# A change to a kernel

A Trainium2 kernel in raw Bass. Each change is traced through the code before it is run; then its result is given, and at the end why.

## The inputs

From the reference program:

~~~python
kernel_name = 'mk_gnn_preln_d2_gnn_r8_b52c8a'
~~~

The reference program's inputs, by name, type and shape:

~~~text
x: float32 [6250, 128]
src: int32 [106250]
dst: int32 [106250]
edge_attr_128: float32 [106250, 128]
edge_weight: float32 [106250]
L0_gnn_W_msg: float32 [384, 128]
L0_gnn_W_self: float32 [128, 128]
L1_gnn_W1_l: float32 [128, 128]
L1_gnn_b1_l: float32 [128]
L1_gnn_W1_r: float32 [128, 128]
L1_gnn_W2_l: float32 [128, 128]
L1_gnn_b2_l: float32 [128]
L1_gnn_W2_r: float32 [128, 128]
~~~

## The kernel

This version passes the check below. Parts that the changes do not touch are left out, as marked.

~~~python
from contextlib import ExitStack
import concourse.bass as bass
from concourse import mybir
P = 128
NODES, EDGES, FEATS = 6250, 106250, 128
BLOCKS = -(-NODES // P)
USED = BLOCKS * P
TILES = 13
CHUNK = P * TILES
CHUNKS = -(-EDGES // CHUNK)
LINE = CHUNKS * TILES
ACC = (BLOCKS + 1) * P
PAD_NODE = ACC - 1
EPS = 1e-5
UNROLL = 7
STEPS = BLOCKS // UNROLL
GROUP = 10
GCOLS = GROUP * BLOCKS
GROUPS = 10
HALF = GROUPS // 2
HNODES = HALF * GROUP
# ... lines 22 to 33 stand in the diff
    f32, i32, f16 = mybir.dt.float32, mybir.dt.int32, mybir.dt.float16
    ALU = mybir.AluOpType
    ACT = mybir.ActivationFunctionType
    AX = mybir.AxisListType
# ... lines 38 to 46 left out
    table_v = [t.rearrange("(t p) f -> p t f", p=P) for t in table]
# ... lines 48 to 52 left out
    with ctx:
        def sb(name, shape, dt=f32):
            return ctx.enter_context(nc.sbuf_tensor(name, shape, dt))
        def ps(name, width=512):
            return ctx.enter_context(nc.psum_tensor(name, [P, width], f32))
# ... lines 58 to 72 stand in the diff
        tiles_at = [region[:, 2 * ACC + n * TILES * FEATS:2 * ACC + (n + 1) * TILES * FEATS] for n in range(5)]
        rows = [tiles_at[b].rearrange("p (j f) -> p j f", j=TILES) for b in range(2)]
        attr = [tiles_at[2 + b].rearrange("p (j f) -> p j f", j=TILES) for b in range(2)]
# ... lines 76 to 82 stand in the diff
        dst_parts = [region[:, GATHERED + h * STAGED:GATHERED + (h + 1) * STAGED].bitcast(f16) for h in range(2)]
        dst_all = region[:, 4 * LINE:5 * LINE].bitcast(i32).rearrange("p (c j) -> p c j", j=TILES)
        junk = [region[:, (5 + n) * LINE:(6 + n) * LINE] for n in range(2)]
# ... lines 86 to 99 left out
        base_f, top_f = early(CHUNKS, f32, 1), early(CHUNKS, f32, 1)
# ... lines 101 to 107 stand in the diff
            return ghot_all[:, at:at + GCOLS], ghot_all[:, at + GCOLS:at + GW]
        def residue_hots(half):
            at = half * HALF * GTILES * GW
# ... lines 111 to 120 left out
        ident = sb("ident", [P, P])
        ones = sb("ones", [P, P])
        eps_col = sb("eps_col", [P, 1])
# ... lines 124 to 133 left out
        inv_deg = sb("inv_deg", [P, BLOCKS])
        unsorted = sb("unsorted", [P, 1])
        span = sb("span", [CHUNKS, 2])
# ... lines 137 to 144 stand in the diff
        top_col = sb("top_col", [P, 1])
        top_one = sb("top_one", [1, 1])
        top_bits = sb("top_bits", [P, 1], i32)
        scale_bits = sb("scale_bits", [P, 1], i32)
        unscale = sb("unscale", [P, 1])
        mark = sb("mark", [1, 1])
        pool_turn = sb("pool_turn", [P, 1])
        psA, psE, psN = ps("psA"), ps("psE"), ps("psN")
# ... lines 153 to 159 stand in the diff
        all_in = sem("all_in")
# ... lines 161 to 164 left out
        pads_made = sem("pads_made")
# ... lines 166 to 172 stand in the diff
        windows = sem("windows")
# ... lines 174 to 181 left out
        stats_ready = [sem(f"stats_ready{p}") for p in range(2)]
        var_ready = [sem(f"var_ready{p}") for p in range(2)]
        std_ready = [sem(f"std_ready{p}") for p in range(2)]
        norm_ready = [sem(f"norm_ready{p}") for p in range(2)]
        h_ready = [sem(f"h_ready{p}") for p in range(3)]
        h_turned = [sem(f"h_turned{p}") for p in range(3)]
        hT_ready = [sem(f"hT_ready{p}") for p in range(3)]
        table_out = [sem(f"table_out{p}") for p in range(3)]
# ... lines 190 to 204 left out
        counts_out = [sem(f"counts_out{h}") for h in range(2)]
        halves_hi = [sem(f"halves_hi{p}") for p in range(3)]
        halves_lo = [sem(f"halves_lo{p}") for p in range(3)]
        ring_in = [[sem(f"ring_in{p}{r}") for r in range(2)] for p in range(3)]
        super_done = [sem(f"super_done{p}") for p in range(3)]
        super_read = [sem(f"super_read{p}") for p in range(3)]
        top_v, top_t = sem("top_v"), sem("top_t")
        sums_ready = [sem(f"sums_ready{p}") for p in range(3)]
        mixed = [sem(f"mixed{p}") for p in range(3)]
# ... lines 214 to 219 stand in the diff
        block = ctx.enter_context(nc.Block())
        def row(t3, t):
            return t3[:, bass.ds(t, 1), :].rearrange("p a f -> p (a f)")
        def load_records(engine, b, c, ks):
            for k in ks:
                first = engine.value_load(below_row[0:1, bass.ds(c * GROUPS + k, 1)], min_val=0, max_val=EDGES)
                engine.dma_start(grec[b][:, k, :, :].rearrange("p h r -> p (h r)"),
                                 record[bass.ds(first * 2, GEDGES * 2)].rearrange("(p n) -> p n", p=P)).then_inc(grec_in[b], 16)
        def pairs(engine, step, last=True):
# ... lines 229 to 234 left out
        def _(sp):
# ... lines 236 to 268 left out
            def step(i, first, last):
                for b in range(2):
                    c = i * 2 + b
                    if not (last and b == 1):
                        if not (first and b == 0):
                            sp.wait_ge(ghot_ready, c * GHOTS)
                        load_records(sp, 1 - b, c + 1, range(HALF))
                    if not last:
                        sp.wait_ge(rows_in[0][b], i * (16 * TILES) + 16 * TILES)
                        load_sources(0, b, c + 2)
                        sp.wait_ge(rows_used[0], c + 1)
                        load_chunk(0, b, c + 2)
            pairs(sp, step)
            fast = sp.value_load(fast_row[0:1, 0:1], min_val=0, max_val=1)
            with sp.If(fast):
                for p in (1, 2):
# ... lines 285 to 297 stand in the diff
                            sp.wait_ge(super_done[p], i * 2 + (r + 1))
                            load_counts(r, i * 2 + (r + 2))
            with sp.Else():
                for h in range(2):
                    sp.wait_ge(counts_out[h], 16 * CHUNKS)
                for p in (1, 2):
                    sp.wait_ge(mixed[0], BLOCKS)
                    sp.wait_ge(rows_used[p - 1], CHUNKS)
                    for b in range(2):
# ... lines 307 to 322 stand in the diff
            pool.iota(block_first_i[:, :], pattern=[[P, BLOCKS]], base=0, channel_multiplier=0).then_inc(consts, 1)
            pool.iota(group_first_i[:, :], pattern=[[GCOLS, GROUPS]], base=0, channel_multiplier=0).then_inc(consts, 1)
            pool.iota(chunk_first_i[:, :], pattern=[[GCOLS * GROUPS, CHUNKS]], base=0, channel_multiplier=0).then_inc(consts, 1)
            pool.iota(below_next[:, 0:1], pattern=[[0, 1]], base=0, channel_multiplier=1).then_inc(consts, 1)
            pool.memset(ones[:, :], 1.0).then_inc(consts, 1)
            pool.memset(eps_col[:, :], EPS).then_inc(consts, 1)
            pool.memset(pad_rec[:, :], float(PAD_NODE * BLOCKS)).then_inc(pads_made, 1)
# ... lines 330 to 343 left out
            def gather(p):
                pool.wait_ge(table_out[p], 16)
                pool.memset(pool_turn[:, :], 0.0).then_inc(turns[p], 1)
                def step(i, first, last):
                    for b in range(2):
                        pool.wait_ge(turns[p], i * 2 + (b + 1))
                        pool.wait_ge(src_in[p][b], i * 16 + 16)
                        if not first:
                            pool.wait_ge(rows_used[p], i * 2 + (b - 1))
                        pool.tensor_tensor(pool_turn[:, :], eps_col[:, :], eps_col[:, :], ALU.add).then_inc(turns[p], 1)
                        for j in range(TILES):
                            pool.indirect_dma_start(
                                out=rows[b][:, j, :], out_offset=None, in_=table[p][:, :],
                                in_offset=bass.IndirectOffsetOnAxis(ap=src_i[b][:, j:j + 1], axis=0),
                            ).then_inc(rows_in[p][b], 16)
# ... lines 359 to 362 left out
            fast = pool.value_load(fast_row[0:1, 0:1], min_val=0, max_val=1)
            with pool.If(fast):
                pass
# ... lines 366 to 371 stand in the diff
                    gather(p)
# ... lines 373 to 388 stand in the diff
                if t > 1:
                    act.wait_ge(line_read[1], t // 2)
                nc.scalar.activation(junk[1], psW[1][:, 0:LINE], ACT.Sign, bias=node_neg[:, t:t + 1], scale=-1.0,
                                     accum_out=in_line[:, t:t + 1])
                nc.scalar.activation(line_no[:, t:t + 1], psW[1][:, LINE:LINE + 1], ACT.Copy).then_inc(line_read[1], 1)
            act.wait_ge(fast_ready, 1)
            def step(i, first, last):
                for b in range(2):
                    c = i * 2 + b
                    if not (last and b == 1):
                        if not (first and b == 0):
                            act.wait_ge(ghot_ready, c * GHOTS)
                        load_records(act, 1 - b, c + 1, range(HALF, GROUPS))
                    for k in range(GROUPS):
                        h, at = k // HALF, k % HALF * GROUP
                        if k % HALF == 0 and not (first and b == 0):
                            act.wait_ge(counts_out[h], c * 16)
                        act.wait_ge(counted, c * GROUPS + (k + 1))
                        nc.scalar.activation(staged[h][:, :, at:at + GROUP], psB[k % 5][:, 0:GCOLS].rearrange("p (d a) -> p a d", a=BLOCKS),
                                             ACT.Copy).then_inc(staged_n, 1)
                        if k % HALF == HALF - 1:
                            act.wait_ge(staged_n, c * GROUPS + (k + 1))
# ... lines 411 to 449 stand in the diff
            pe.wait_ge(span_v, 2)
            nc.tensor.transpose(psS[0:CHUNKS, 0:P], dst_min[:, :], ident[:, :]).then_inc(span_t, 1)
            nc.tensor.transpose(psS[0:CHUNKS, P:2 * P], dst_max[:, :], ident[:, :]).then_inc(span_t, 1)
            pe.wait_ge(span_v, 4)
            for n in range(2):
                nc.tensor.matmul(psS[0:1, n * CHUNKS:(n + 1) * CHUNKS], span[:, n:n + 1], ident[0:CHUNKS, 0:CHUNKS],
# ... lines 456 to 475 stand in the diff
                                done = nc.tensor.matmul(to, ones[0:1, :], bias_row[0:1, p - 1, :], start=first, stop=last)
                            else:
# ... lines 478 to 484 stand in the diff
                if t % UNROLL == 0:
# ... lines 486 to 488 left out
                for lo, hi in ((0, 512), (512, LINE + 1)):
                    for n in range(2):
                        last = nc.tensor.matmul(psW[t % 2][:, lo:hi], row_pick[:, t, :], dst_parts[n][:, lo:hi],
                                                start=(n == 0), stop=(n == 1))
                last.then_inc(lined, 1)
            pe.wait_ge(test_v, 1)
            nc.tensor.transpose(psS[0:1, 0:P], unsorted[:, :], ident[:, :]).then_inc(test_t, 1)
# ... lines 496 to 506 left out
            def segment_sums(p):
                wins = pe.alloc_register(f"pe_wins{p}")
                pe.reg_mov(wins, 0)
                def step(i, first, last):
                    for b in range(2):
                        c = i * 2 + b
                        more = pe.value_load(more_row[0:1, bass.ds(c, 1)], min_val=0, max_val=BLOCKS)
                        def window():
                            pe.reg_add(wins, wins, 1)
                            count = pe.snap(wins, min_val=1, max_val=CHUNKS * BLOCKS)
                            pe.wait_ge(rows_in[p][b], (i + 1) * (16 * TILES))
                            if p == 0:
                                pe.wait_ge(attr_in[b], (i + 1) * 16)
                            pe.wait_ge(hot_ready[p], count)
                            return sum_window(p, b)
                        with pe.If(more):
                            with pe.Fori(0, more) as w:
                                window()[1].then_inc(win_done[p], 1)
                        used, summed = window()
                        if p == 0:
                            used.then_inc(rows_used[p], 1)
                        summed.then_inc(win_done[p], 1)
                        if p == 0:
                            for k in range(GROUPS):
                                if not (first and b == 0 and k < 5):
                                    pe.wait_ge(staged_n, c * GROUPS + (k - 4))
                                for h in range(GTILES):
                                    pe.wait_ge(ghot_ready, c * GHOTS + (k // HALF + 1 + k * GTILES + h + 1))
                                    keys, residues = ghot(k, h)
                                    done = nc.tensor.matmul(psB[k % 5][:, 0:GCOLS], residues, keys, start=(h == 0), stop=(h == GTILES - 1))
                                done.then_inc(counted, 1)
                pairs(pe, step, last=False)
# ... lines 539 to 577 stand in the diff
            def settle(instruction):
# ... lines 579 to 596 stand in the diff
            nc.vector.tensor_scalar(work_b, src_line, P - 1, None, ALU.bitwise_and).then_inc(parts_i, 1)
            nc.vector.tensor_scalar(part_i[0], dst_line, -P, None, ALU.bitwise_and).then_inc(parts_i, 1)
            nc.vector.tensor_scalar(part_i[1], dst_line, P - 1, None, ALU.bitwise_and).then_inc(parts_i, 1)
            dve.wait_ge(parts_a, 1)
            nc.vector.scalar_tensor_tensor(out=record_sb[:, :, 0], in0=dst_line, scalar=float(BLOCKS), in1=work_a,
                                           op0=ALU.mult, op1=ALU.add).then_inc(record_made, 1)
            nc.vector.tensor_copy(line_first[:, 0:1], dst_line[:, 0:1]).then_inc(lines_f, 1)
            nc.vector.tensor_copy(line_first[:, 1:2], next_line[:, LINE - 1:LINE]).then_inc(lines_f, 1)
# ... lines 605 to 615 stand in the diff
            dve.wait_ge(span_t, 4)
            nc.vector.tensor_copy(base_f[:, :], psS[0:1, 0:CHUNKS]).then_inc(span_v, 1)
            nc.vector.tensor_scalar(top_f[:, :], psS[0:1, CHUNKS:2 * CHUNKS], float(NODES - 1), None, ALU.min).then_inc(span_v, 1)
# ... lines 619 to 625 left out
            nc.vector.tensor_copy(base_bc[:, :], psS[:, 0:CHUNKS]).then_inc(windows, 1)
# ... lines 627 to 634 left out
            nc.vector.tensor_scalar(node_neg[:, :], node_f[:, :], -0.5, None, ALU.add).then_inc(picks_base, 1)
            def pick(s):
                lo = s * UNROLL
# ... lines 638 to 640 left out
                settle(nc.vector.tensor_tensor(pick_other, cols, line_hi[:, lo:lo + UNROLL].unsqueeze(2).to_broadcast(bc), ALU.is_le))
                nc.vector.tensor_tensor(row_pick[:, lo:lo + UNROLL, :], pick_work, pick_other, ALU.mult).then_inc(picks, 1)
            for s in range(STEPS):
# ... lines 644 to 655 stand in the diff
                    dve.wait_ge(line_read[0], t // 2)
                nc.vector.tensor_scalar(junk[0], psW[0][:, 0:LINE], node_f[:, t:t + 1], None, ALU.is_lt, ALU.add,
                                        accum_out=in_line[:, t:t + 1])
# ... lines 659 to 664 left out
            nc.vector.tensor_scalar(below_i[:, :], in_line[:, :], float(EDGES), None, ALU.min).then_inc(tests_ready, 1)
# ... lines 666 to 736 left out
            def count_groups(i, b, first):
# ... lines 738 to 743 left out
                for half in range(2):
# ... lines 745 to 751 left out
                    for k in ks:
                        for h in range(GTILES):
                            nc.vector.tensor_scalar(ghot(k, h)[0], iota_h[:, 0:GCOLS], gkey[b][:, k, h:h + 1], None,
                                                    ALU.is_equal).then_inc(ghot_ready, 1)
            dve.wait_ge(table_out[0], 16)
# ... lines 757 to 802 stand in the diff
                dve.wait_ge(slow_self, 1)
                nc.vector.reciprocal(accN[:, 0:USED], accN[:, 0:USED]).then_inc(slow_self, 1)
# ... lines 805 to 844 stand in the diff
# ... lines 845 to 869 left out
~~~

## The check

Each version is built for the chip and then run in the instruction-level simulator with its race detector on. The run must end, and the outputs must be finite and agree with the reference within bounds. A version can fail by a data race, a semaphore race, a deadlock, NaN or inf, wrong values, a read of memory that it has not written, or a refusal by the build. The simulator fills memory that was never written with NaN and refuses most reads of bytes that still belong to an earlier tile.

## Change 1, to the kernel above

~~~diff
--- before.py
+++ after.py
@@ -22,12 +22,14 @@
 GTILES = 2
 GEDGES = GTILES * P
 HALVES = 2 * CHUNKS
-SUPER = 8
+SUPER = 9
 SNODES = SUPER * HNODES
-SUPERS = HALVES // SUPER
+SUPERS = 2 * STEPS
+SEGMENTS = ((0, 2), (2, 4), (4, 6), (6, 7))
 SCALE_1 = 2048.0
 assert STEPS * UNROLL == BLOCKS and CHUNKS % 2 == 0 and CHUNKS * GROUPS * GROUP >= NODES
-assert GCOLS <= 512 and SUPERS * SUPER == HALVES and SUPERS % 2 == 0 and SCALE_1 * P ** 0.5 < 65504
+assert GCOLS <= 512 and SUPERS * SUPER <= HALVES and SUPERS * SNODES >= NODES and SCALE_1 * P ** 0.5 < 65504
+assert 2 * SNODES >= UNROLL * P and SUPERS * SNODES <= ACC
 W_I, W_J, W_E, W_SELF, W1_L, W1_R, W2_L, W2_R = range(8)
 FAST_1, FAST_2 = 0, 1
 def gnn_program(nc, x, src, dst, edge_attr, edge_weight, weights, biases, out):
@@ -58,15 +60,15 @@
         def sem(name):
             return ctx.enter_context(nc.semaphore(name))
         x_sb = sb("x_sb", [P, BLOCKS, FEATS])
-        h_wide = sb("h_wide", [P, UNROLL + BLOCKS, FEATS])
-        h_sb = h_wide[:, UNROLL:UNROLL + BLOCKS, :]
-        halves = h_wide[:, 0:BLOCKS, :].rearrange("p t f -> p (t f)").bitcast(f16).rearrange("p (t h f) -> p t h f", t=BLOCKS, h=2)
+        h_sb = sb("h_sb", [P, BLOCKS, FEATS])
+        halves = h_sb[:, :, :].rearrange("p t f -> p (t f)").bitcast(f16).rearrange("p (t h f) -> p t h f", t=BLOCKS, h=2)
         hT = sb("hT", [P, USED])
         accA = sb("accA", [P, ACC])
+        z_sb = accA[:, 0:USED].rearrange("p (t f) -> p t f", f=FEATS)
         GATHERED = 2 * ACC + 5 * TILES * FEATS
         STAGED = BLOCKS * HNODES // 2
         RING = SUPER * BLOCKS * HNODES // 2
-        REGION = max(GATHERED + 2 * STAGED, 2 * RING)
+        REGION = max(GATHERED + 2 * STAGED, 2 * ACC + RING)
         region = sb("region", [P, REGION])
         accE = region[:, 0:ACC]
         accN = region[:, ACC:2 * ACC]
@@ -76,7 +78,8 @@
         onehot = tiles_at[4].rearrange("p (j f) -> p j f", j=TILES)
         staged = [region[:, GATHERED + h * STAGED:GATHERED + (h + 1) * STAGED].bitcast(f16)
                   .rearrange("p (a d) -> p a d", a=BLOCKS) for h in range(2)]
-        ring = [region[:, r * RING:(r + 1) * RING].bitcast(f16) for r in range(2)]
+        assert RING <= 2 * ACC
+        ring = [region[:, at:at + RING].bitcast(f16) for at in (2 * ACC, 0)]
         src_line, dst_line, next_line, work_a, work_b = (t[:, 0:LINE].bitcast(i32) for t in tiles_at[:5])
         record_sb = region[:, 0:2 * LINE].rearrange("p (q r) -> p q r", r=2)
         part_i = [region[:, (2 + n) * LINE:(3 + n) * LINE].bitcast(i32) for n in range(2)]
@@ -101,7 +104,7 @@
         below_i, below_next = early(BLOCKS, i32), early(BLOCKS, i32)
         GW = GCOLS + P
         GHOTS = GROUPS * GTILES + 2
-        ghot_all = h_wide[:, :, :].rearrange("p t f -> p (t f)").bitcast(f16)
+        ghot_all = h_sb[:, :, :].rearrange("p t f -> p (t f)").bitcast(f16)
         assert GROUPS * GTILES * GW <= 2 * BLOCKS * FEATS
         def ghot(k, h):
             at = (k * GTILES + h) * GW
@@ -137,8 +140,9 @@
         base_row = sb("base_row", [1, CHUNKS + 1], i32)
         more_row = sb("more_row", [1, CHUNKS + 1], i32)
         base_bc = sb("base_bc", [P, CHUNKS])
-        stats = hT[:, 0:6 * BLOCKS].rearrange("p (t s) -> p t s", s=6)
-        meanvar = hT[:, 6 * BLOCKS:8 * BLOCKS].rearrange("p (t s) -> p t s", s=2)
+        stats = sb("stats", [P, BLOCKS, 6])
+        meanvar = sb("meanvar", [P, BLOCKS, 2])
+        top_parts = sb("top_parts", [P, len(SEGMENTS)])
         std = sb("std", [P, BLOCKS])
         rstd = sb("rstd", [P, BLOCKS])
         shift = sb("shift", [P, BLOCKS])
@@ -153,7 +157,10 @@
         psW = [ps(f"psW{n}", 1024) for n in range(2)]
         psS = ps("psS")
         psB = [psW[n // 2][:, n % 2 * 512:n % 2 * 512 + 512] for n in range(4)] + [psS[:, :]]
-        bank = psB[0:4] + [psA[:, :], psE[:, :], psN[:, :]]
+        mix_bank = psB[0:4]
+        turn_bank = {0: [psA[:, :], psE[:, :], psN[:, :]], 1: [psN[:, :], psS[:, :]], 2: [psN[:, :], psS[:, :]]}
+        def bank_users(banks, t):
+            return next((u + 1 for u in range(t - 1, -1, -1) if u % UNROLL % len(banks) == t % UNROLL % len(banks)), 0)
         scaled = scale_bits[:, :].bitcast(f32)
         const_in = sem("const_in")
         line_in = sem("line_in")
@@ -166,7 +173,6 @@
         record_made = sem("record_made")
         parts_a, lines_f, picks_base = sem("parts_a"), sem("lines_f"), sem("picks_base")
         unsorted_ready, test_v = sem("unsorted_ready"), sem("test_v")
-        mix_part = {p: sem(f"mix_part{p}") for p in (1, 2)}
         slow_self = sem("slow_self")
         record_out = sem("record_out")
         span_v, span_t = sem("span_v"), sem("span_t")
@@ -214,6 +220,7 @@
         mix_read = [sem(f"mix_read{p}") for p in range(3)]
         soft_max = sem("soft_max")
         soft_exp = sem("soft_exp")
+        soft_shift = sem("soft_shift")
         soft_ln = sem("soft_ln")
         out_ready = sem("out_ready")
         out_done = sem("out_done")
@@ -285,13 +292,13 @@
                     def load_counts(r, s):
                         sp.dma_start(ring[r].rearrange("p (c n) -> p c n", c=SUPER),
                                      counts[bass.ds(s * SUPER, SUPER), :, :].rearrange("c p n -> p c n")).then_inc(ring_in[p][r], 16)
-                    if p == 1:
-                        for h in range(2):
-                            sp.wait_ge(counts_out[h], 16 * CHUNKS)
-                        sp.wait_ge(mixed[0], BLOCKS)
-                    else:
-                        sp.wait_ge(super_done[1], SUPERS)
                     for r in range(2):
+                        if p == 1:
+                            for h in range(2):
+                                sp.wait_ge(counts_out[h], 16 * CHUNKS)
+                            sp.wait_ge((sums_ready, mixed)[r][0], (1, BLOCKS)[r])
+                        else:
+                            sp.wait_ge(super_done[1], SUPERS - 1 + r)
                         load_counts(r, r)
                     with sp.Fori(0, SUPERS // 2 - 1) as i:
                         for r in range(2):
@@ -307,16 +314,18 @@
                         load_sources(p, b, b)
                         load_chunk(p, b, b)
                     sp.wait_ge(h_ready[p], BLOCKS)
-                    sp.dma_start(table_v[p], h_sb[:, :, :]).then_inc(table_out[p], 16)
+                    sp.dma_start(table_v[p], z_sb).then_inc(table_out[p], 16)
                     with sp.Fori(0, CHUNKS // 2 - 1) as i:
                         for b in range(2):
                             sp.wait_ge(rows_in[p][b], i * (16 * TILES) + 16 * TILES)
                             load_sources(p, b, i * 2 + (b + 2))
                             sp.wait_ge(rows_used[p], i * 2 + (b + 1))
                             load_chunk(p, b, i * 2 + (b + 2))
-            sp.wait_ge(out_ready, BLOCKS)
-            sp.dma_start(out.rearrange("(t p) f -> p t f", p=P), h_sb[:, :, :]).then_inc(out_done, 16)
-            sp.wait_ge(out_done, 16)
+            with sp.Fori(0, STEPS) as i:
+                sp.wait_ge(out_ready, i * UNROLL + UNROLL)
+                sp.dma_start(out.rearrange("(t p) f -> p t f", p=P)[:, bass.ds(i * UNROLL, UNROLL), :],
+                             z_sb[:, bass.ds(i * UNROLL, UNROLL), :]).then_inc(out_done, 16)
+            sp.wait_ge(out_done, 16 * STEPS)
         @block.gpsimd
         def _(pool):
             pool.iota(iota_i[:, :], pattern=[[1, 512]], base=0, channel_multiplier=0).then_inc(consts, 1)
@@ -366,6 +375,10 @@
             with pool.Else():
                 for p in (1, 2):
                     pool.wait_ge(mixed[p - 1], BLOCKS)
+                    pool.wait_ge(table_out[p], 16)
+                    pool.wait_ge(h_turned[p], BLOCKS)
+                    if p == 1:
+                        pool.wait_ge(halves_lo[1], STEPS)
                     pool.memset(accA[:, :], 0.0).then_inc(acc_zero[p], 1)
                     if p == 1:
                         pool.memset(accN, 0.0).then_inc(acc_zero[p], 1)
@@ -373,16 +386,30 @@
         @block.scalar
         def _(act):
             act.wait_ge(consts, 13)
-            def norm(p):
-                act.wait_ge(var_ready[p], BLOCKS)
-                nc.scalar.activation(std[:, :], meanvar[:, :, 1], ACT.Sqrt, bias=eps_col[:, 0:1]).then_inc(std_ready[p], 1)
-                act.wait_ge(norm_ready[p], 1)
-                with act.Fori(0, STEPS) as i:
+            def norm(p, to):
+                def deviations(i):
+                    act.wait_ge(var_ready[p], i * UNROLL + UNROLL)
+                    at = bass.ds(i * UNROLL, UNROLL)
+                    nc.scalar.activation(std[:, at], meanvar[:, at, 1], ACT.Sqrt, bias=eps_col[:, 0:1]).then_inc(std_ready[p], 1)
+                def rows_of(i):
+                    act.wait_ge(norm_ready[p], i + 1)
                     for k in range(UNROLL):
                         t = i * UNROLL + k
-                        nc.scalar.activation(row(h_sb, t), row(x_sb, t), ACT.Relu, bias=shift[:, bass.ds(t, 1)],
+                        nc.scalar.activation(row(to, t), row(x_sb, t), ACT.Relu, bias=shift[:, bass.ds(t, 1)],
                                              scale=rstd[:, bass.ds(t, 1)]).then_inc(h_ready[p], 1)
-            norm(0)
+                    if p == 1:
+                        high_half(1, i)
+                deviations(0)
+                with act.Fori(1, STEPS) as i:
+                    deviations(i)
+                    rows_of(i - 1)
+                rows_of(STEPS - 1)
+            def high_half(p, i):
+                at = bass.ds(i * UNROLL, UNROLL)
+                act.wait_ge(h_ready[p], i * UNROLL + UNROLL)
+                nc.scalar.activation(halves[:, at, 0, :], z_sb[:, at, :], ACT.Copy,
+                                     scale=SCALE_1 if p == 1 else scaled[:, 0:1]).then_inc(halves_hi[p], 1)
+            norm(0, h_sb)
             act.wait_ge(picks_base, 1)
             for t in range(1, BLOCKS, 2):
                 act.wait_ge(lined, t + 1)
@@ -411,39 +438,26 @@
                             act.dma_start(counts[bass.ds(c * 2 + h, 1), :, :].rearrange("a p n -> p (a n)"),
                                           staged[h].rearrange("p a d -> p (a d)")).then_inc(counts_out[h], 16)
             pairs(act, step)
-            norm(1)
+            norm(1, z_sb)
             fast = act.value_load(fast_row[0:1, 0:1], min_val=0, max_val=1)
-            def high_halves(p):
-                def step(i, first):
-                    for k in range(UNROLL):
-                        t = i * UNROLL + k
-                        act.wait_ge(h_ready[p], t + 1)
-                        if not first:
-                            act.wait_ge(h_turned[p], t - (UNROLL - 1))
-                            act.wait_ge(halves_lo[p], t - (UNROLL - 1))
-                        nc.scalar.activation(halves[:, bass.ds(t, 1), 0, :].rearrange("p a f -> p (a f)"), row(h_sb, t), ACT.Copy,
-                                             scale=SCALE_1 if p == 1 else scaled[:, 0:1]).then_inc(halves_hi[p], 1)
-                step(0, True)
-                with act.Fori(1, STEPS) as i:
-                    step(i, False)
-            with act.If(fast):
-                high_halves(1)
             with act.Fori(0, STEPS) as i:
                 for k in range(UNROLL):
                     t = i * UNROLL + k
                     act.wait_ge(mix_read[1], t + 1)
-                    nc.scalar.activation(row(h_sb, t), row(h_sb, t), ACT.Relu).then_inc(h_ready[2], 1)
+                    nc.scalar.activation(row(z_sb, t), row(z_sb, t), ACT.Relu).then_inc(h_ready[2], 1)
             with act.If(fast):
-                act.wait_ge(top_v, 6)
-                high_halves(2)
-            act.wait_ge(soft_max, 1)
-            with act.Fori(0, STEPS) as i:
-                for k in range(UNROLL):
-                    t = i * UNROLL + k
-                    nc.scalar.activation(region[:, bass.ds(t * P, P)], row(h_sb, t), ACT.Exp,
-                                         bias=shift[:, bass.ds(t, 1)], accum_out=rstd[:, bass.ds(t, 1)]).then_inc(soft_exp, 1)
-            act.wait_ge(soft_exp, BLOCKS)
-            nc.scalar.activation(std[:, :], rstd[:, :], ACT.Ln).then_inc(soft_ln, 1)
+                act.wait_ge(top_v, 6 + len(SEGMENTS))
+                with act.Fori(0, STEPS) as i:
+                    high_half(2, i)
+            for n, (lo, hi) in enumerate(SEGMENTS):
+                act.wait_ge(soft_max, n + 1)
+                with act.Fori(lo, hi) as i:
+                    for k in range(UNROLL):
+                        t = i * UNROLL + k
+                        nc.scalar.activation(hT[:, bass.ds(t * P, P)], row(z_sb, t), ACT.Exp,
+                                             bias=shift[:, bass.ds(t, 1)], accum_out=rstd[:, bass.ds(t, 1)]).then_inc(soft_exp, 1)
+                act.wait_ge(soft_exp, hi * UNROLL)
+                nc.scalar.activation(std[:, lo * UNROLL:hi * UNROLL], rstd[:, lo * UNROLL:hi * UNROLL], ACT.Ln).then_inc(soft_ln, 1)
         @block.tensor
         def _(pe):
             pe.wait_ge(consts, 13)
@@ -456,20 +470,21 @@
                                  start=True, stop=True).then_inc(span_t, 1)
             pe.wait_ge(span_v, 6)
             nc.tensor.matmul(psS[:, 0:CHUNKS], ones[0:1, :], base_f[0:1, :], start=True, stop=True).then_inc(span_t, 1)
-            def turn(p):
-                for t in range(BLOCKS):
+            def turn(p, lo, hi):
+                for t in range(lo * UNROLL, hi * UNROLL):
                     pe.wait_ge(h_ready[p], t + 1)
-                    if t >= UNROLL:
-                        pe.wait_ge(hT_ready[p], t - UNROLL + 1)
-                    nc.tensor.transpose(bank[t % UNROLL][:, 0:P], h_sb[:, t, :], ident[:, :]).then_inc(h_turned[p], 1)
-            def mix(p):
+                    if bank_users(turn_bank[p], t):
+                        pe.wait_ge(hT_ready[p], bank_users(turn_bank[p], t))
+                    nc.tensor.transpose(turn_bank[p][t % UNROLL % len(turn_bank[p])][:, 0:P], (h_sb if p == 0 else z_sb)[:, t, :],
+                                        ident[:, :]).then_inc(h_turned[p], 1)
+            def mix(p, lo, hi):
                 groups = {0: (((accN, W_I), (accA, W_J), (accE, W_E), (hT, W_SELF)),),
                           1: (((accA, W1_L),), ((hT, W1_R), None)), 2: (((accA, W2_L),), ((hT, W2_R), None))}[p]
-                for t in range(BLOCKS):
-                    if t >= UNROLL:
-                        pe.wait_ge(mix_read[p], t - UNROLL + 1)
+                for t in range(lo * UNROLL, hi * UNROLL):
+                    if bank_users(mix_bank, t):
+                        pe.wait_ge(mix_read[p], bank_users(mix_bank, t))
                     for g, terms in enumerate(groups):
-                        to = bank[t % UNROLL][:, g * FEATS:(g + 1) * FEATS]
+                        to = mix_bank[t % UNROLL % len(mix_bank)][:, g * FEATS:(g + 1) * FEATS]
                         for n, term in enumerate(terms):
                             first, last = n == 0, n == len(terms) - 1
                             if term is None:
@@ -478,7 +493,7 @@
                                 done = nc.tensor.matmul(to, term[0][:, t * P:(t + 1) * P], w_sb[:, term[1], :], start=first, stop=last)
                     done.then_inc(mixed[p], 1)
             pe.wait_ge(const_in, 48)
-            turn(0)
+            turn(0, 0, STEPS)
             pe.wait_ge(hT_ready[0], BLOCKS)
             pe.wait_ge(parts_f, 4)
             for t in range(BLOCKS):
@@ -539,39 +554,52 @@
             segment_sums(0)
             pe.wait_ge(sums_ready[0], 1)
             pe.wait_ge(staged_n, CHUNKS * GROUPS)
-            mix(0)
+            for s in range(STEPS + 2):
+                if s < STEPS:
+                    mix(0, s, s + 1)
+                if s >= 2:
+                    turn(1, s - 2, s - 1)
+            pe.wait_ge(mix_read[0], BLOCKS)
+            pe.wait_ge(hT_ready[1], BLOCKS)
             fast = pe.value_load(fast_row[0:1, 0:1], min_val=0, max_val=1)
-            for p in (1, 2):
-                if p == 2:
-                    pe.wait_ge(mix_read[1], BLOCKS)
-                turn(p)
-                pe.wait_ge(hT_ready[p], BLOCKS)
-                with pe.If(fast):
-                    if p == 2:
-                        pe.wait_ge(top_v, 1)
+            def sum_supers(p, lo, hi):
+                with pe.Fori(lo, hi) as i:
+                    for r in range(2):
+                        pe.wait_ge(ring_in[p][r], (i + 1) * 16)
+                        pe.wait_ge(super_read[p], i * 2 + (r + 1))
+                        tiles = ring[r].rearrange("p (c a d) -> p c a d", c=SUPER, a=BLOCKS)
+                        for a in range(BLOCKS):
+                            if a % UNROLL == 0:
+                                pe.wait_ge(halves_lo[p], a // UNROLL + 1)
+                            for n in range(2):
+                                last = nc.tensor.matmul((psA, psE)[r][:, 0:SNODES].rearrange("p (c d) -> p c d", c=SUPER), halves[:, a, n, :], tiles[:, :, a, :],
+                                                        start=(a == 0 and n == 0), stop=(a == BLOCKS - 1 and n == 1))
+                        last.then_inc(super_done[p], 1)
+            with pe.If(fast):
+                for p in (1, 2):
+                    for n, (lo, hi) in enumerate(SEGMENTS):
+                        sum_supers(p, lo, hi)
+                        if p == 1 and n:
+                            turn(2, *SEGMENTS[n - 1])
+                        pe.wait_ge(super_read[p], 2 * hi + 2)
+                        mix(p, lo, hi)
+                    if p == 1:
+                        turn(2, *SEGMENTS[-1])
+                        pe.wait_ge(mix_read[1], BLOCKS)
+                        pe.wait_ge(hT_ready[2], BLOCKS)
+                        pe.wait_ge(top_v, 1 + len(SEGMENTS))
                         nc.tensor.transpose(psS[0:1, 0:P], top_col[:, :], ident[:, :]).then_inc(top_t, 1)
-                        pe.wait_ge(top_v, 2)
+                        pe.wait_ge(top_v, 2 + len(SEGMENTS))
                         nc.tensor.matmul(psS[:, 0:1], ones[0:1, :], top_one[0:1, 0:1], start=True, stop=True).then_inc(top_t, 1)
-                    pe.wait_ge(halves_hi[p], BLOCKS)
-                    pe.wait_ge(halves_lo[p], BLOCKS)
-                    def multiply(i, first):
-                        for r in range(2):
-                            pe.wait_ge(ring_in[p][r], (i + 1) * 16)
-                            if not first:
-                                pe.wait_ge(super_read[p], i * 2 + (r - 1))
-                            tiles = ring[r].rearrange("p (c a d) -> p c a d", c=SUPER, a=BLOCKS)
-                            for a in range(BLOCKS):
-                                for n in range(2):
-                                    last = nc.tensor.matmul((psA, psE)[r][:, 0:SNODES].rearrange("p (c d) -> p c d", c=SUPER), halves[:, a, n, :], tiles[:, :, a, :],
-                                                            start=(a == 0 and n == 0), stop=(a == BLOCKS - 1 and n == 1))
-                            last.then_inc(super_done[p], 1)
-                    multiply(0, True)
-                    with pe.Fori(1, SUPERS // 2) as i:
-                        multiply(i, False)
-                with pe.Else():
+            with pe.Else():
+                for p in (1, 2):
                     segment_sums(p)
-                pe.wait_ge(sums_ready[p], 1)
-                mix(p)
+                    pe.wait_ge(sums_ready[p], 1)
+                    mix(p, 0, STEPS)
+                    if p == 1:
+                        turn(2, 0, STEPS)
+                        pe.wait_ge(mix_read[1], BLOCKS)
+                        pe.wait_ge(hT_ready[2], BLOCKS)
         @block.vector
         def _(dve):
             chain = [0]
@@ -579,18 +607,17 @@
                 chain[0] += 1
                 instruction.then_inc(v_self, 1)
                 dve.wait_ge(v_self, chain[0])
-            def stats_of(p):
-                with dve.Fori(0, STEPS) as i:
-                    for k in range(UNROLL):
-                        t = i * UNROLL + k
-                        nc.vector.bn_stats(stats[:, bass.ds(t, 1), :].rearrange("p a f -> p (a f)"), row(x_sb, t)).then_inc(stats_ready[p], 1)
-                dve.wait_ge(stats_ready[p], BLOCKS)
-                for t in range(BLOCKS):
+            def stats_of(p, s):
+                for t in range(s * UNROLL, (s + 1) * UNROLL):
+                    nc.vector.bn_stats(stats[:, t, :], x_sb[:, t, :]).then_inc(stats_ready[p], 1)
+                dve.wait_ge(stats_ready[p], (s + 1) * UNROLL)
+                for t in range(s * UNROLL, (s + 1) * UNROLL):
                     nc.vector.bn_aggr(meanvar[:, t, :], stats[:, t, :]).then_inc(var_ready[p], 1)
-            def scales_of(p):
-                dve.wait_ge(std_ready[p], 1)
-                settle(nc.vector.reciprocal(rstd[:, :], std[:, :]))
-                nc.vector.scalar_tensor_tensor(out=shift[:, :], in0=meanvar[:, :, 0], scalar=-1.0, in1=rstd[:, :],
+            def scales_of(p, s):
+                at = slice(s * UNROLL, (s + 1) * UNROLL)
+                dve.wait_ge(std_ready[p], s + 1)
+                settle(nc.vector.reciprocal(rstd[:, at], std[:, at]))
+                nc.vector.scalar_tensor_tensor(out=shift[:, at], in0=meanvar[:, at, 0], scalar=-1.0, in1=rstd[:, at],
                                                op0=ALU.mult, op1=ALU.mult).then_inc(norm_ready[p], 1)
             dve.wait_ge(line_in, 48)
             nc.vector.tensor_scalar(work_a, src_line, P.bit_length() - 1, None, ALU.arith_shift_right).then_inc(parts_a, 1)
@@ -605,11 +632,14 @@
             settle(nc.vector.tensor_tensor(junk[0], dst_line, next_line, ALU.is_gt))
             nc.vector.tensor_reduce(unsorted[:, :], junk[0], AX.X, ALU.max).then_inc(unsorted_ready, 1)
             dve.wait_ge(const_in, 48)
-            stats_of(0)
+            for s in range(STEPS):
+                stats_of(0, s)
+                if s:
+                    scales_of(0, s - 1)
             dve.wait_ge(all_in, 16)
             nc.vector.tensor_reduce(dst_min[:, :], dst_all, AX.X, ALU.min).then_inc(span_v, 1)
             nc.vector.tensor_reduce(dst_max[:, :], dst_all, AX.X, ALU.max).then_inc(span_v, 1)
-            scales_of(0)
+            scales_of(0, STEPS - 1)
             dve.wait_ge(span_t, 2)
             nc.vector.tensor_reduce(span[:, 0:1], psS[0:CHUNKS, 0:P], AX.X, ALU.min).then_inc(span_v, 1)
             nc.vector.tensor_reduce(span[:, 1:2], psS[0:CHUNKS, P:2 * P], AX.X, ALU.max).then_inc(span_v, 1)
@@ -644,12 +674,13 @@
                 if s:
                     dve.wait_ge(picks, s)
                 pick(s)
-            def keep_turned(p):
-                with dve.Fori(0, STEPS) as i:
+            def keep_turned(p, lo, hi):
+                with dve.Fori(lo, hi) as i:
                     for k in range(UNROLL):
                         dve.wait_ge(h_turned[p], i * UNROLL + (k + 1))
-                        nc.vector.tensor_copy(hT[:, bass.ds((i * UNROLL + k) * P, P)], bank[k][:, 0:P]).then_inc(hT_ready[p], 1)
-            keep_turned(0)
+                        nc.vector.tensor_copy(hT[:, bass.ds((i * UNROLL + k) * P, P)],
+                                              turn_bank[p][k % len(turn_bank[p])][:, 0:P]).then_inc(hT_ready[p], 1)
+            keep_turned(0, 0, STEPS)
             for t in range(0, BLOCKS, 2):
                 dve.wait_ge(lined, t + 1)
                 if t:
@@ -757,46 +788,92 @@
             segment_sums(0)
             dve.wait_ge(hT_ready[0], BLOCKS)
             nc.vector.tensor_tensor(accN[:, 0:USED], accN[:, 0:USED], hT[:, :], ALU.mult).then_inc(sums_ready[0], 1)
-            with dve.Fori(0, STEPS) as i:
-                for k in range(UNROLL):
-                    t = i * UNROLL + k
-                    dve.wait_ge(mixed[0], t + 1)
-                    nc.vector.tensor_tensor(row(x_sb, t), row(x_sb, t), bank[k][:, 0:FEATS], ALU.add).then_inc(mix_read[0], 1)
-            dve.wait_ge(mix_read[0], BLOCKS)
-            stats_of(1)
-            scales_of(1)
-            keep_turned(1)
+            def low_half(p, i):
+                at = bass.ds(i * UNROLL, UNROLL)
+                dve.wait_ge(halves_hi[p], i + 1)
+                nc.vector.scalar_tensor_tensor(out=halves[:, at, 1, :], in0=z_sb[:, at, :], scalar=SCALE_1 if p == 1 else scaled[:, 0:1],
+                                               in1=halves[:, at, 0, :], op0=ALU.mult, op1=ALU.subtract).then_inc(halves_lo[p], 1)
+            for s in range(STEPS + 2):
+                if s < STEPS:
+                    for t in range(s * UNROLL, (s + 1) * UNROLL):
+                        dve.wait_ge(mixed[0], t + 1)
+                        nc.vector.tensor_tensor(x_sb[:, t, :], x_sb[:, t, :], mix_bank[t % UNROLL % len(mix_bank)][:, 0:FEATS], ALU.add).then_inc(mix_read[0], 1)
+                if 1 <= s <= STEPS:
+                    scales_of(1, s - 1)
+                if s < STEPS:
+                    dve.wait_ge(mix_read[0], (s + 1) * UNROLL)
+                    stats_of(1, s)
+                if s >= 2:
+                    keep_turned(1, s - 2, s - 1)
+                    low_half(1, s - 2)
             dve.wait_ge(fast_ready, 1)
             fast = dve.value_load(fast_row[0:1, 0:1], min_val=0, max_val=1)
-            def low_halves(p):
-                with dve.Fori(0, STEPS) as i:
-                    for k in range(UNROLL):
-                        t = i * UNROLL + k
-                        dve.wait_ge(halves_hi[p], t + 1)
-                        nc.vector.scalar_tensor_tensor(out=halves[:, bass.ds(t, 1), 1, :].rearrange("p a f -> p (a f)"), in0=row(h_sb, t),
-                                                       scalar=SCALE_1 if p == 1 else scaled[:, 0:1],
-                                                       in1=halves[:, bass.ds(t, 1), 0, :].rearrange("p a f -> p (a f)"),
-                                                       op0=ALU.mult, op1=ALU.subtract).then_inc(halves_lo[p], 1)
-            def keep_sums(p):
-                with dve.Fori(0, SUPERS // 2) as i:
+            def keep_sums(p, lo, hi):
+                with dve.Fori(lo, hi) as i:
                     for r in range(2):
                         s = i * 2 + r
                         dve.wait_ge(super_done[p], s + 1)
                         nc.vector.tensor_scalar(accA[:, bass.ds(s * SNODES, SNODES)], (psA, psE)[r][:, 0:SNODES],
                                                 1.0 / SCALE_1 if p == 1 else unscale[:, 0:1], None, ALU.mult).then_inc(super_read[p], 1)
-                dve.wait_ge(super_read[p], SUPERS)
-            def mixed_rows(p):
-                with dve.Fori(0, STEPS) as i:
+            def mixed_rows(p, lo, hi):
+                with dve.Fori(lo, hi) as i:
                     for k in range(UNROLL):
                         t = i * UNROLL + k
+                        from_bank = mix_bank[k % len(mix_bank)]
                         dve.wait_ge(mixed[p], t + 1)
-                        nc.vector.tensor_scalar(row(h_sb, t), bank[k][:, 0:FEATS], inv_deg[:, bass.ds(t, 1)], None, ALU.mult).then_inc(mix_part[p], 1)
-                        dve.wait_ge(mix_part[p], t + 1)
-                        nc.vector.tensor_tensor(row(h_sb, t), row(h_sb, t), bank[k][:, FEATS:2 * FEATS], ALU.add).then_inc(mix_read[p], 1)
+                        nc.vector.scalar_tensor_tensor(out=row(z_sb, t), in0=from_bank[:, 0:FEATS], scalar=inv_deg[:, bass.ds(t, 1)],
+                                                       in1=from_bank[:, FEATS:2 * FEATS], op0=ALU.mult, op1=ALU.add).then_inc(mix_read[p], 1)
+            def soft_max_of(lo, hi):
+                dve.wait_ge(mix_read[2], hi * UNROLL)
+                nc.vector.tensor_reduce(shift[:, lo * UNROLL:hi * UNROLL], z_sb[:, lo * UNROLL:hi * UNROLL, :], AX.X, ALU.max,
+                                        negate=True).then_inc(soft_max, 1)
+            def output(n, lo, hi):
+                dve.wait_ge(soft_ln, n + 1)
+                at = slice(lo * UNROLL, hi * UNROLL)
+                nc.vector.tensor_tensor(shift[:, at], shift[:, at], std[:, at], ALU.subtract).then_inc(soft_shift, 1)
+                dve.wait_ge(soft_shift, n + 1)
+                with dve.Fori(lo, hi) as i:
+                    for k in range(UNROLL):
+                        t = i * UNROLL + k
+                        nc.vector.scalar_tensor_tensor(out=row(z_sb, t), in0=row(z_sb, t), scalar=shift[:, bass.ds(t, 1)],
+                                                       in1=row(x_sb, t), op0=ALU.add, op1=ALU.add).then_inc(out_ready, 1)
+            def top_of(n, lo, hi):
+                dve.wait_ge(h_ready[2], hi * UNROLL)
+                nc.vector.tensor_reduce(top_parts[:, n:n + 1], z_sb[:, lo * UNROLL:hi * UNROLL, :].rearrange("p t f -> p (t f)"),
+                                        AX.X, ALU.max).then_inc(top_v, 1)
             with dve.If(fast):
-                low_halves(1)
-                keep_sums(1)
-                nc.vector.memset(mark[:, :], 0.0).then_inc(sums_ready[1], 1)
+                for p in (1, 2):
+                    nc.vector.memset(mark[:, :], 0.0).then_inc(super_read[p], 2)
+                for n, (lo, hi) in enumerate(SEGMENTS):
+                    keep_sums(1, lo, hi)
+                    if n:
+                        keep_turned(2, *SEGMENTS[n - 1])
+                        top_of(n - 1, *SEGMENTS[n - 1])
+                    mixed_rows(1, lo, hi)
+                keep_turned(2, *SEGMENTS[-1])
+                top_of(n, *SEGMENTS[-1])
+                parts = len(SEGMENTS)
+                dve.wait_ge(top_v, parts)
+                nc.vector.tensor_reduce(top_col[:, :], top_parts[:, :], AX.X, ALU.max).then_inc(top_v, 1)
+                dve.wait_ge(top_t, 1)
+                nc.vector.tensor_reduce(top_one[:, :], psS[0:1, 0:P], AX.X, ALU.max).then_inc(top_v, 1)
+                dve.wait_ge(top_t, 2)
+                nc.vector.tensor_scalar(top_bits[:, :].bitcast(f32), psS[:, 0:1], 2.0 ** -60, None, ALU.max).then_inc(top_v, 1)
+                dve.wait_ge(top_v, parts + 3)
+                nc.vector.tensor_scalar(top_bits[:, :], top_bits[:, :], 0x7F800000, None, ALU.bitwise_and).then_inc(top_v, 1)
+                dve.wait_ge(top_v, parts + 4)
+                nc.vector.tensor_scalar(scale_bits[:, :], top_bits[:, :], -1.0, float((127 + 127 + 14) << 23), ALU.mult, ALU.add).then_inc(top_v, 1)
+                nc.vector.tensor_scalar(unscale[:, :], top_bits[:, :].bitcast(f32), 2.0 ** -14, None, ALU.mult).then_inc(top_v, 1)
+                dve.wait_ge(top_v, parts + 6)
+                with dve.Fori(0, STEPS) as i:
+                    low_half(2, i)
+                for n, (lo, hi) in enumerate(SEGMENTS):
+                    keep_sums(2, lo, hi)
+                    if n:
+                        output(n - 1, *SEGMENTS[n - 1])
+                    mixed_rows(2, lo, hi)
+                    soft_max_of(lo, hi)
+                output(n, *SEGMENTS[-1])
             with dve.Else():
                 segment_sums(1)
                 nc.vector.tensor_scalar(accN[:, 0:USED], accN[:, 0:USED], 1.0, None, ALU.max).then_inc(slow_self, 1)
@@ -805,40 +882,15 @@
                 nc.vector.memset(inv_deg[:, :], 1.0).then_inc(slow_self, 1)
                 dve.wait_ge(slow_self, 3)
                 nc.vector.tensor_tensor(accA[:, 0:USED], accA[:, 0:USED], accN[:, 0:USED], ALU.mult).then_inc(sums_ready[1], 1)
-                dve.wait_ge(table_out[1], 16)
-            mixed_rows(1)
-            keep_turned(2)
-            with dve.If(fast):
-                dve.wait_ge(h_ready[2], BLOCKS)
-                nc.vector.tensor_reduce(top_col[:, :], h_sb[:, :, :].rearrange("p t f -> p (t f)"), AX.X, ALU.max).then_inc(top_v, 1)
-                dve.wait_ge(top_t, 1)
-                nc.vector.tensor_reduce(top_one[:, :], psS[0:1, 0:P], AX.X, ALU.max).then_inc(top_v, 1)
-                dve.wait_ge(top_t, 2)
-                nc.vector.tensor_scalar(top_bits[:, :].bitcast(f32), psS[:, 0:1], 2.0 ** -60, None, ALU.max).then_inc(top_v, 1)
-                dve.wait_ge(top_v, 3)
-                nc.vector.tensor_scalar(top_bits[:, :], top_bits[:, :], 0x7F800000, None, ALU.bitwise_and).then_inc(top_v, 1)
-                dve.wait_ge(top_v, 4)
-                nc.vector.tensor_scalar(scale_bits[:, :], top_bits[:, :], -1.0, float((127 + 127 + 14) << 23), ALU.mult, ALU.add).then_inc(top_v, 1)
-                nc.vector.tensor_scalar(unscale[:, :], top_bits[:, :].bitcast(f32), 2.0 ** -14, None, ALU.mult).then_inc(top_v, 1)
-                dve.wait_ge(top_v, 6)
-                low_halves(2)
-                keep_sums(2)
-                nc.vector.memset(mark[:, :], 0.0).then_inc(sums_ready[2], 1)
-            with dve.Else():
+                mixed_rows(1, 0, STEPS)
+                keep_turned(2, 0, STEPS)
                 segment_sums(2)
                 nc.vector.tensor_tensor(accA[:, 0:USED], accA[:, 0:USED], accN[:, 0:USED], ALU.mult).then_inc(sums_ready[2], 1)
-                dve.wait_ge(table_out[2], 16)
-            mixed_rows(2)
-            dve.wait_ge(mix_read[2], BLOCKS)
-            nc.vector.tensor_reduce(shift[:, :], h_sb[:, :, :], AX.X, ALU.max, negate=True).then_inc(soft_max, 1)
-            dve.wait_ge(soft_max, 1)
-            dve.wait_ge(soft_ln, 1)
-            settle(nc.vector.tensor_tensor(shift[:, :], shift[:, :], std[:, :], ALU.subtract))
-            with dve.Fori(0, STEPS) as i:
-                for k in range(UNROLL):
-                    t = i * UNROLL + k
-                    nc.vector.scalar_tensor_tensor(out=row(h_sb, t), in0=row(h_sb, t), scalar=shift[:, bass.ds(t, 1)],
-                                                   in1=row(x_sb, t), op0=ALU.add, op1=ALU.add).then_inc(out_ready, 1)
+                mixed_rows(2, 0, STEPS)
+                for n, (lo, hi) in enumerate(SEGMENTS):
+                    soft_max_of(lo, hi)
+                for n, (lo, hi) in enumerate(SEGMENTS):
+                    output(n, lo, hi)
 def kernel(x, src, dst, edge_attr_128, edge_weight, L0_gnn_W_msg, L0_gnn_W_self, L1_gnn_W1_l, L1_gnn_b1_l,
            L1_gnn_W1_r, L1_gnn_W2_l, L1_gnn_b2_l, L1_gnn_W2_r):
     import numpy as np
~~~

### Trace

1. The hunks in order.
 - SUPER becomes 9 and SUPERS 14; SEGMENTS is new.
 - `h_wide` becomes `h_sb`, and `halves` and `ghot_all` alias it. `z_sb` aliases `accA`. `ring` moves to columns 2*ACC and 0.
 - `stats`, `meanvar` and `top_parts` become tensors of their own.
 - `bank` splits into `mix_bank` (psW) and `turn_bank`. `mix_part` goes and `soft_shift` comes.
 - SP: ring waits, table from `z_sb`, output in STEPS pieces. Pool: three waits before `memset(accA)`.
 - ACT: `norm` by steps, `high_half`, segmented exp into `hT`.
 - PE: ranged `turn` and `mix`, `sum_supers`.
 - DVE: ranged statistics, `low_half`, `mixed_rows` as one instruction, two memsets of `mark`, segmented softmax and output.

2. Sizes. BLOCKS=49, USED=6272, ACC=6400, CHUNKS=64, HALVES=128, HNODES=50 and SNODES=450. SUPERS*SUPER = 126 <= 128. SUPERS*SNODES = 6300, which is >= 6250 and <= 6400. 2*450 = 900 >= 896. All the asserts hold, and 450 fp32 columns fit one bank.

3. Space. RING is 9*49*25 = 11025 columns. REGION is max(23570, 23825), up 255 columns or 1020 B. `stats`, `meanvar` and `top_parts` add 1176+392+16 B, while `h_wide` gives back 7*128*4 = 3584 B. The total falls.

4. Does a ring load land on live data? Ring 0 covers 12800..23825, that is the edge tiles and `staged`. It waits for both `counts_out` at 16*CHUNKS and for `sums_ready[0]`, which follows DVE's segment sums. The end of that function is left out. Ring 1 covers 0..11025, that is accE and part of accN, and waits for `mixed[0]` at 49. In pass 2 the loads wait for super_done[1] at 13 and 14, exactly the last users of rings 0 and 1. No printed overlap remains.

5. Does `z_sb` in accA destroy sums still needed? In pass 0, `norm(1, z_sb)` step i needs norm_ready[1] >= i+1. That follows std, statistics and mix_read[0] of those seven blocks, so `mix(0)` has read their accA columns. In pass 1, segment (0,2) fills columns 0..1800 and rows up to 1792 are mixed. Z rows then overwrite 0..1792, leaving 1792..1800 for block 14. The next sums begin at 1800. The last segment ends at 6300. The columns fit.

6. Ring counts on PE. `memset(mark).then_inc(super_read[p], 2)` seeds 2. Trip i=0 asks 1 and 2; i=1 asks 3 and 4, meaning supers 0 and 1 have been read; i=6 asks 13 and 14. Before `mix`, `2 * hi + 2` is 6 for hi=2, or four real reads plus the seed. For hi=7 it is 16. The counts agree.

7. Can the segments deadlock? For n=1, PE sums, then runs `turn(2, 0, 2)`, needing h_ready[2] from ACT's Relu, fed by `mixed_rows(1, 0, 2)`, already issued on DVE. DVE runs `keep_sums`, then `keep_turned`, in the same order. `bank_users` for t=7 on two banks gives the latest earlier user of bank 0, t=6, so the wait is 7. No cycle appears. `top_v` counts 4 parts, then 5, 6, 7, 8, 10, matching ACT's `6 + len(SEGMENTS)`.

8. Slow branch. Pool's memset of accA waits for table_out, h_turned and, for p=1, `halves_lo[1]`, so the readers of z are done. The unconditional `low_half(1, s - 2)` supplies those seven increments. That suspicion closes.

9. `mixed_rows` now has `in0=from_bank[:, 0:FEATS]` and `in1=from_bank[:, FEATS:2 * FEATS]`, both PSUM. The removed pair took one PSUM tensor each. The Trainium skill's PSUM page says a VectorE instruction may take at most one PSUM tensor input; with two, the second reads as zeros and no error is reported. On the chip the W1_R and W2_R terms would vanish. Whether the simulator or builder enforces this is not shown, so wrong values are a real risk.

10. Neighbours of the new memsets. The lines are `for p in (1, 2): nc.vector.memset(mark[:, :], 0.0).then_inc(super_read[p], 2)`. Both write the same `[1, 1]` bytes, back to back on DVE. Does anything order the second write after the first? No `dve.wait_ge` stands between, and the increments go to different semaphores which DVE does not wait on there. In the old code the two `mark` memsets lay a whole pass apart, with many waits between.

11. Does issue order on DVE suffice? The Trainium skill's VectorE page says the drain is a start-to-start gap and not a data-visibility fence; it describes same-engine read-after-write and is silent on two writes. The kernel itself treats rewrites of scratch as needing a wait. ACT does `act.wait_ge(line_read[1], t // 2)`, on its own increment, before rewriting `junk[1]`. DVE has `if s: dve.wait_ge(picks, s)` before it rewrites the pick scratch. Pool waits on `turns[p]` before rewriting `pool_turn`. ACT's wait guards nothing else visible on that line. The memset pair lacks any such wait, so two unordered writes of `mark` stand.

12. Other same-engine rewrites. `keep_sums` over z waits for super_done, which follows halves_lo. `output` waits for soft_shift. Exp into `hT` waits for soft_max, which follows `mix(2)`. These close.

13. Forecast. The `mark` pair is reached on entering the fast branch, on every schedule, before any pass 1 result is mixed, so the race detector should report it first. The two-PSUM operand comes later and would show as wrong values, or as a refusal if the build tests it. A pass would need both the detector to accept in-order DVE writes and the simulator to read two PSUM inputs.

Verdict before the run: it fails with a data race (chance of passing: 30 in 100).

### Result

The version was refused by the build.

~~~text
AssertionError: scalar_tensor_tensor: in0 and in1 cannot both be in PSUM; an instruction reads at most one non-scalar input from PSUM (copy one to SBUF first)
  line 919, in kernel: gnn_program(nc, *aps, out)
  line 603, in gnn_program: @block.vector
  line 852, in _: mixed_rows(1, lo, hi)
  line 824, in mixed_rows: nc.vector.scalar_tensor_tensor(out=row(z_sb, t), in0=from_bank[:, 0:FEATS], scalar=inv_deg[:, bass.ds(t, 1)],
~~~

## Trying a fix

Step 9 found this fault: `in0` and `in1` in the message are the two halves of `from_bank`, both in psW, reached from line 852, `mixed_rows(1, lo, hi)`. One half must pass through SBUF first, with a wait; no other printed Vector call takes two PSUM tensors.

~~~diff
--- before.py
+++ after.py
@@ -174,4 +174,5 @@
         parts_a, lines_f, picks_base = sem("parts_a"), sem("lines_f"), sem("picks_base")
         unsorted_ready, test_v = sem("unsorted_ready"), sem("test_v")
+        mix_part = sem("mix_part")
         slow_self = sem("slow_self")
         record_out = sem("record_out")
@@ -822,6 +823,8 @@
                         from_bank = mix_bank[k % len(mix_bank)]
                         dve.wait_ge(mixed[p], t + 1)
+                        nc.vector.tensor_copy(row(z_sb, t), from_bank[:, FEATS:2 * FEATS]).then_inc(mix_part, 1)
+                        dve.wait_ge(mix_part, t + ((p - 1) * BLOCKS + 1))
                         nc.vector.scalar_tensor_tensor(out=row(z_sb, t), in0=from_bank[:, 0:FEATS], scalar=inv_deg[:, bass.ds(t, 1)],
-                                                       in1=from_bank[:, FEATS:2 * FEATS], op0=ALU.mult, op1=ALU.add).then_inc(mix_read[p], 1)
+                                                       in1=row(z_sb, t), op0=ALU.mult, op1=ALU.add).then_inc(mix_read[p], 1)
             def soft_max_of(lo, hi):
                 dve.wait_ge(mix_read[2], hi * UNROLL)
~~~

The copy lands in row t of `z_sb`, whose accA columns `mixed[p]` has released, and the combine then reads one PSUM tensor. `mix_part` counts 1 to 49 in pass 1 and 50 to 98 in pass 2, and the kernel holds as many semaphores as before the change. The build should pass; the unwaited pair of `mark` memsets from step 10 may then show as a race, which keeps the odds near even. Chance of passing: 46 in 100.

The patched version failed with a data race.

~~~text
RaceCondition: Single-core race (core 0)
WRITE(mark) without proper synchronization with prior op WRITE(mark) which is DVE instruction #3054, but this WRITE is only synchronized with DVE instructions through #3050.
Prior Instruction I-9749 : DVE Memset out=[dt.float32@mark_set:[[1, 1], [1, 1]]] mode=Const constant=0  update:S[super_read1]+=2
Current Instruction I-9750 : DVE Memset out=[dt.float32@mark_set:[[1, 1], [1, 1]]] mode=Const constant=0  update:S[super_read2]+=2
~~~

### A second try, on top of the first

The first fault is gone: the build accepts the patched `mixed_rows`, and the fault that step 10 found, hidden until now, shows. The message names two memsets of the same `[1, 1]` tensor `mark`, I-9749 raising `super_read1` by 2 and I-9750 raising `super_read2` by 2. DVE is synchronized only through its instruction #3050, while the first memset is #3054. Change 1 put both into one loop on entry to the fast branch, where nothing awaits the first completion. Issue order does not prove that the first write has landed. A repair must make DVE wait for it. `super_read[p]` already carries the increment and starts at 0, so a wait for 2 is exact and needs neither a new tensor nor a new semaphore.

~~~diff
--- before.py
+++ after.py
@@ -848,4 +848,5 @@
                 for p in (1, 2):
                     nc.vector.memset(mark[:, :], 0.0).then_inc(super_read[p], 2)
+                    dve.wait_ge(super_read[p], 2)
                 for n, (lo, hi) in enumerate(SEGMENTS):
                     keep_sums(1, lo, hi)
~~~

DVE now sees the first memset complete before it issues the second. The wait cannot hang, since its own memset supplies the 2, and every later increment of `super_read[p]` follows the wait on DVE. PE's counts stay as they were. The remaining risk is a further fault behind this one, in the reuse of accA by `z_sb` or in the segment order, whose traced counts hold; left-out lines could still hide one. Chance of passing: 73 in 100.

The patched version passed the check.

The runs confirm two faults, a Vector call with two PSUM tensors and the pair of `mark` writes; the patched version was not run on a chip. The patch cures both, though the wait on `super_read[p]` in the trip with p = 2 is not needed. Both memsets store 0.0 and no printed line reads `mark`, so the unordered pair by itself would not change an output; the wait gives the order that the detector asks for. It gives up the single-instruction form of `mixed_rows`. "The two halves of `from_bank`" are two 128-column slices of 512. "A repair must make DVE wait" is too strong: distinct bytes would also do.

## Why change 1 failed

The deciding rule is that a Vector instruction reads at most one tensor input from PSUM; the Trainium skill's PSUM page states it. `inv_deg` is a pointer scalar in SBUF and does not count. Before the change, `tensor_scalar` left its product in an SBUF row, so `tensor_tensor` read one PSUM slice.

The second rule, as the race detector applied it to DVE here, is that issue order is not enough: a rewrite of the same bytes needs proof that the earlier write has completed. Earlier, a whole pass of waits between the two memsets gave it.

On a chip. The build refuses this version, so no program exists and nothing reaches a chip.

The trace in hindsight. Step 9 found the first fault, but left open "whether the simulator or builder enforces this". Step 13 went wrong in ranking: it set the `mark` pair first because it is "reached on entering the fast branch". A build refusal comes before any run, so branch order in the simulator cannot put a race ahead of it. The check lists "a refusal by the build" as a failure of its own.

Steps 10 and 11 are confirmed as well: once the build accepted the kernel, the detector reported that pair.

To carry over. When a VectorE instruction takes two tensor inputs, as the fused `scalar_tensor_tensor` does here, check which memory each one lives in: at most one may be in PSUM. Here the build refused two, and a refusal comes before any race the simulator might report.
